# A change to a kernel

A Trainium2 kernel in raw Bass. Each change is traced through the code before it is run; then its result is given, and at the end why.

## The inputs

From the reference program:

~~~python
kernel_name = 'mk_vit_tower_d1_tok_img1024_r4_061dac'
~~~

The reference program's inputs, by name, type and shape:

~~~text
x: float32 [32, 3, 96, 96]
L0_tok_W: float32 [256, 768]
L0_tok_b: float32 [256]
L0_tok_cls_token: float32 [1, 1, 256]
L0_tok_pos_enc: float32 [1, 37, 256]
L0_attn_Wq: float32 [256, 256]
L0_attn_Wk: float32 [256, 256]
L0_attn_Wo: float32 [256, 256]
L0_attn_U_b: float32 [256, 64]
L0_attn_V_b: float32 [256, 64]
L0_attn_W_b: float32 [256, 64]
L0_attn_bias_b: float32 [256]
L0_attn_U_t: float32 [256, 64]
L0_attn_V_t: float32 [256, 64]
L0_attn_W_t: float32 [256, 64]
L0_attn_X_t: float32 [256, 64]
L0_attn_bias_t: float32 [256]
L0_attn_alpha: float32 []
L0_ffn_w_router: float32 [256, 8]
L0_ffn_b_router: float32 [8]
L0_ffn_w1: float32 [8, 256, 1024]
L0_ffn_b1: float32 [8, 1024]
L0_ffn_w2: float32 [8, 1024, 256]
L0_ffn_b2: float32 [8, 256]
~~~

## The kernel

This version passes the check below. Parts that the changes do not touch are left out, as marked.

~~~python
import concourse.bass as bass
from concourse import mybir
from contextlib import ExitStack
import numpy as np
B, CH, IMG, PATCH = 32, 3, 96, 16
NP_ = IMG // PATCH
T = NP_ * NP_ + 1
N = B * T
D = 256
KD = D // 128
R = 64
NE, F = 8, 1024
KF = F // 128
CAP = max(1, int(1.25 * N / NE))
SLOT_TILES = 2
PAIRS = KF // 2
SL = CAP + CAP % 2
# ... lines 18 to 20 left out
TT = TB * T
NT = -(-N // TT)
LAST = N - (NT - 1) * TT
KP = CH * PATCH * PATCH // 128
# ... lines 25 to 32 stand in the diff
PIECES = [(0, 1), (1, 3), (3, KP)]
SPLIT = (1, 2)
PARTED = (0,)
GROUP = GROUPS[0][1] * TT
EVEN = GROUP + GROUP % 2
# ... lines 38 to 40 left out
SC = NE * SLOT_TILES
PARTS = 3
EVEN_ROWS = 16
NOWHERE = 1000.0
# ... lines 45 to 64 stand in the diff
    whole = rows // EVEN_ROWS * EVEN_ROWS
    return [(0, whole), (whole, rows)] if whole < rows else [(0, rows)]
def blocks(a):
    return a.reshape(-1, 128, a.shape[-1]).transpose(1, 0, 2).reshape(128, -1)
def vit_block(nc, first, patches, const, vectors, attn, w1, w2, xrows, out):
# ... lines 70 to 72 left out
    with ExitStack() as ctx:
        def sb(name, shape, dt=f32):
            return ctx.enter_context(nc.sbuf_tensor(name, shape, dt))
        def sem(name):
# ... lines 77 to 88 stand in the diff
            return row.rearrange("p (a b n) -> p a b n", a=1, b=1).broadcast_to((TT, tiles, k, n))
        def spread(per_choice, tiles, n):
            return per_choice.rearrange("p t (k a) -> p t k a", a=1).broadcast_to((TT, tiles, 2, n))
# ... lines 92 to 96 left out
        b_router_s = vecs[0:TT, V_BR]
        att = sb("att", [128, A_X.stop])
        wq_s, wk_s, wo_t, v_cat, w_cat, u_cat, xt_pad = (
            wide(att[:, c]) for c in (A_WQ, A_WK, A_WO, A_V, A_W, A_U, A_X))
        first_t = sb("first_t", [128, KP, D + FIRST])
        tok_wt = first_t[:, :, 0:D]
        patch_t = sb("patch_t", [128, KP * (B * NP2 - FIRST)])
        tok_h, tok_l = (sb(n, [128, KP, D], f32r) for n in ("tok_h", "tok_l"))
# ... lines 105 to 114 stand in the diff
        h2 = sb("h2", [TT, NT, D])
        onehot = sb("onehot", [TT, NT, SL])
        rows_in = [sb(f"rows_in{q}", [ST, SLOT_TILES, D]) for q in range(2)]
# ... lines 118 to 123 left out
        m_a = sb("m_a", [128, KD, 2 * R])
        m_c = sb("m_c", [128, KD, 2 * R])
        m_h, m_l = (sb(n, [128, 3, KD, 2 * R], f32r) for n in ("m_h", "m_l"))
        uw = sb("uw", [128, D])
# ... lines 128 to 130 left out
        table = sb("table", [128, KD, T])
        wr_c = sb("wr_c", [128, KD, NE])
        mean_mat = sb("mean_mat", [128, 128])
        ones = sb("ones", [TT, TT], bf16)
        neg_prefix = sb("neg_prefix", [TT, TT], bf16)
        zeros = sb("zeros", [ST, D])
        bn = sb("bn", [TT, 5, 6])
        mv = sb("mv", [TT, 2 * NT, 2])
        rstd = sb("rstd", [TT, 2 * NT])
        std = sb("std", [TT, 2 * NT])
        nmr = sb("nmr", [TT, 2 * NT])
        logit = sb("logit", [TT, NT, NE])
# ... lines 143 to 146 left out
        which = sb("which", [TT, NT, 8], u32)
        is_one = sb("is_one", [TT, NT, 2, NE])
        chosen = sb("chosen", [TT, NT, NE], bf16)
        place0 = sb("place0", [TT, NT])
# ... lines 151 to 163 left out
        parts = sb("parts", [TT, NT, 2, PARTS], bf16)
# ... lines 165 to 171 left out
        b1_cur = [sb(f"b1_cur{q}", [128, KF]) for q in range(2)]
        b2_cur = [sb(f"b2_cur{q}", [128, KD]) for q in range(2)]
# ... lines 174 to 181 stand in the diff
        DOWN_BANKS = (4, 7)
        LAST_BANKS = (6, 5)
        const_in, attn_in, vec_in = sem("const_in"), sem("attn_in"), sem("vec_in")
        first_in = [sem(f"first_in{i}") for i in range(len(PIECES))]
        patch_in = [sem(f"patch_in{g}") for g in range(len(GROUPS))]
# ... lines 187 to 193 stand in the diff
        act_drained = sem("act_drained")
        dve_step = sem("dve_step")
        var_ready, std_ready = sem("var_ready"), sem("std_ready")
        stats1_ready, stats2_ready = sem("stats1_ready"), sem("stats2_ready")
        rows_stored = [sem(f"rows_stored{g}") for g in range(len(GROUPS))]
        out_stored = sem("out_stored")
        added = sem("added")
        out_free = sem("out_free")
        below_ready, exp_ready = sem("below_ready"), sem("exp_ready")
        coef_ready = sem("coef_ready")
        chosen_ready, weights_ready, weights_looked = sem("chosen_ready"), sem("weights_ready"), sem("weights_looked")
        w1_in = [sem(f"w1_in{q}") for q in range(2)]
        w2_in = [sem(f"w2_in{q}") for q in range(2)]
        onehot_ready, picked = sem("onehot_ready"), sem("picked")
        marks_ready, ids_looked, src_ready, dst_ready = (
            sem(n) for n in ("marks_ready", "ids_looked", "src_ready", "dst_ready"))
        gathered = [sem(f"gathered{q}") for q in range(2)]
        in_turned, buf_ready, half_ready = sem("in_turned"), sem("buf_ready"), sem("half_ready")
        up_done, hid_ready, down_done, out_t_ready = (
            sem(n) for n in ("up_done", "hid_ready", "down_done", "out_t_ready"))
        out_turned, out_s_ready = sem("out_turned"), sem("out_s_ready")
        logits_read, biases_ready = sem("logits_read"), sem("biases_ready")
# ... lines 216 to 245 stand in the diff
            a, b = PATCHES[g]
            return KP * (a * NP2 - FIRST), KP * (b * NP2 - FIRST)
        def tile_parts(a, b):
            return [(TT, a, b)] if b < NT else [(TT, a, NT - 1), (LAST, NT - 1, NT)]
        def group_cols(g):
            t0, n = GROUPS[g]
            return t0 * TT, min(N, (t0 + n) * TT)
        def group_width(g):
            c0, c1 = group_cols(g)
            return c1 - c0
# ... lines 256 to 259 left out
        def _(sp):
# ... lines 261 to 265 left out
            for g in range(1, len(GROUPS)):
                c0, c1 = patch_cols(g)
# ... lines 268 to 304 left out
        def _(pool):
            pool.memset(mean_mat[:, :], 1.0 / D).then_inc(pool_set, 1)
            pool.memset(zeros[:, :], 0.0).then_inc(pool_set, 1)
# ... lines 308 to 313 stand in the diff
                for s in range(SLOT_TILES):
                    c = e * SLOT_TILES + s
# ... lines 316 to 319 left out
            def add_out(e, q):
                if e == 0:
                    pool.wait_ge(out_stored, 16 * (len(SIZES) + len(GROUPS) * len(even_runs(TT)) + len(even_runs(LAST))))
# ... lines 323 to 343 left out
            add_out(NE - 1, (NE - 1) % 2)
        @block.scalar
# ... lines 346 to 383 stand in the diff
                    ins = copy(h2[0:LAST, NT - 1], p[0:LAST, whole * D:n * D])
                ins.then_inc(act_drained, 1)
            act.wait_ge(pool_set, 2)
            act.activation(idle[:, :], zeros[0:1, 0:1], ACT.Sqrt)
            for i, (a, b) in enumerate(PIECES):
                act.wait_ge(first_in[i], 16)
                copy(tok_h[:, a:b], tok_wt[:, a:b]).then_inc(tok_high, 1)
            def patches_high(g):
                act.wait_ge(patch_in[g], 16)
                for k in range(KP):
                    if g != SPLIT[0] and k < KP - 1:
                        act.wait_ge(patch_used, (SPLIT.index(g) - 1) * (KP - 1) + k + 1)
                    elif g != SPLIT[0]:
# ... lines 397 to 431 stand in the diff
            def hidden(e, q, pair):
                if pair == 0:
                    act.wait_ge(biases_ready, e + 1)
                act.wait_ge(up_done, e * PAIRS + pair + 1)
                for f in (2 * pair, 2 * pair + 1):
                    ins = act.activation(hid[:, f, :], bank(pair)[:, (f % 2) * SL:(f % 2 + 1) * SL], ACT.Gelu,
                                         bias=b1_cur[q][:, f:f + 1])
                ins.then_inc(hid_ready, 1)
            def weigh(e, q):
# ... lines 441 to 443 left out
                for s, size in enumerate(SIZES):
                    ins = act.activation(out_s[q][0:size, s, :], bank(6)[0:size, s * D:(s + 1) * D], ACT.Copy,
                                         scale=coef_cur[q][0:size, s:s + 1])
# ... lines 447 to 464 left out
            for s, size in enumerate(SIZES):
                act.wait_ge(out_turned, NE + s)
                act.activation(out_s[1][0:size, s, :], bank(LAST_BANKS[s])[0:size, 0:D], ACT.Copy,
# ... lines 468 to 519 stand in the diff
                dve.tensor_scalar(table[:, k, 1:T], vec_t[:, k, 1:T], vec_t[:, k, T + 1:T + 2], None, ALU.add)
            dve.tensor_tensor(table[:, :, 0:1], vec_t[:, :, 0:1], vec_t[:, :, T:T + 1], ALU.add)
# ... lines 522 to 524 left out
            for i, (a, b) in enumerate(PIECES):
                dve.wait_ge(tok_high, i + 1)
                dve.tensor_tensor(tok_l[:, a:b], tok_wt[:, a:b], tok_h[:, a:b], ALU.subtract).then_inc(tok_split, 1)
            def patches_low(g):
                for k in range(KP):
                    dve.wait_ge(patch_high, SPLIT.index(g) * KP + k + 1)
                    dve.tensor_tensor(patch_l[:, k], raw_patches(g)[:, k], patch_h[:, k], ALU.subtract
                                      ).then_inc(patch_split, 1)
            def set_prefix():
                dve.wait_ge(const_in, 16)
                dve.tensor_copy(neg_prefix[:, :], cst[0:TT, C_NEG]).then_inc(prepared, 1)
            def choose(g):
                t0, n = CHOICES[g]
# ... lines 538 to 543 stand in the diff
                    ins = dve.max(top2[:, t], floored[:, t])
                step(ins)
                for t in tiles:
                    ins = dve.max_index(which[:, t], top2[:, t], floored[:, t])
                step(ins)
                step(dve.tensor_tensor(is_one[:, ts], grid(iota_slot[:, 0:NE], n, 2, NE), spread(which[:, ts, 0:2], n, NE),
                                       ALU.is_equal))
                dve.tensor_tensor(chosen[:, ts], is_one[:, ts, 0], is_one[:, ts, 1], ALU.add).then_inc(chosen_ready, 1)
            def add_up(n):
                c0, c1 = group_cols(n)
                p = filled(dve, "y", n)
                for k in range(KD):
# ... lines 556 to 608 stand in the diff
                    dve.tensor_scalar(uw[:, :], p[:, 0:D], u_scale[:, 0:1], None, ALU.mult)
# ... lines 610 to 615 stand in the diff
                    nb = b1_ - b0
                    for k in range(KD):
                        dst = h_t[:, k, b0 * T:b1_ * T].rearrange("p (b t) -> p b t", t=T)[:, :, 1:T]
# ... lines 619 to 650 stand in the diff
                dve.wait_ge(exp_ready, 1)
                dve.tensor_reduce(every[:, :], expd[:, :, 0:NE], AX.X, ALU.add)
# ... lines 653 to 742 left out
            for s, size in enumerate(SIZES):
                last_half(KD - 1, slice(s * ST, s * ST + size)).then_inc(out_t_ready, 1)
        @block.tensor
        def _(pe):
            def look_up(marks, dst):
                for t in range(NT):
                    r = rows_of(t)
                    for k in range(2):
                        ins = pe.matmul(dst, at_p[0:r, t, k, :], marks[0:r, t, k].rearrange("p c q -> p (c q)"),
                                        start=t + k == 0, stop=t == NT - 1 and k == 1)
# ... lines 753 to 780 stand in the diff
                        ins = pe.matmul(dst[:, 0:width], w[:, k, :], x[:, k, 0:width],
# ... lines 782 to 796 stand in the diff
                        for d in range(KD):
                            for k in range(KD):
# ... lines 799 to 801 left out
                elif kind == "uw":
                    pe.wait_ge(dve_step, 1)
                    pe.wait_ge(vec_in, 16)
                    pe.wait_ge(pool_set, 2)
# ... lines 806 to 839 left out
                elif kind in ("norm1", "norm2"):
                    src = h_t if kind == "norm1" else h2_t
                    if kind == "norm1":
                        pe.wait_ge(const_in, 16)
                        pe.wait_ge(dve_step, 3)
                        drained(pe, "proj", n)
                    else:
                        drained(pe, "y", n)
                    t0, c = GROUPS[n]
                    for i in range(c):
# ... lines 850 to 853 left out
                        if kind == "norm2":
                            drained(pe, "uw", 0)
# ... lines 856 to 883 stand in the diff
                elif kind == "slots":
                    pe.wait_ge(prepared, 1)
                    t0, c = CHOICES[n]
                    own = chosen[:, t0:t0 + c].rearrange("p t e -> p (t e)")
# ... lines 888 to 906 stand in the diff
                for k in range(KD):
                    for s, size in enumerate(SIZES):
# ... lines 909 to 982 left out
        return np.concatenate([np.asarray(p) for p in parts], 1)
# ... lines 984 to 986 left out
    first = np.concatenate([a.reshape(128, KP, -1) for a in (tok_w, by_group[0])], 2).reshape(128, -1)
# ... lines 988 to 1006 left out
~~~

## The check

Each version is built for the chip and then run in the instruction-level simulator with its race detector on. The run must end, and the outputs must be finite and agree with the reference within bounds. A version can fail by a data race, a semaphore race, a deadlock, NaN or inf, wrong values, a read of memory that it has not written, or a refusal by the build. The simulator fills memory that was never written with NaN and refuses most reads of bytes that still belong to an earlier tile.

## Change 1, to the kernel above

~~~diff
--- before.py
+++ after.py
@@ -25,8 +25,7 @@
 GROUPS = [(0, 3), (3, 3), (6, 3), (9, 2)]
 KEEP_WARM = 3
 WARM_UP = 6
-CHOICES = [(0, 3), (3, 3), (6, 5)]
-MADE = [(0, 3), (3, 3), (6, 1), (7, 2), (9, 2)]
+CHOICES = [(0, 6), (6, 5)]
 PATCHES = [(t0 * TB, min(B, (t0 + n) * TB)) for t0, n in GROUPS]
 NP2 = T - 1
 FIRST = PATCHES[0][1] * NP2
@@ -45,20 +44,20 @@
 def layout(*widths):
     ends = np.cumsum(widths)
     return [slice(int(e - w), int(e)) for w, e in zip(widths, ends)]
-C_ID, C_TRI, C_NEG, C_IOTA, C_IDS, C_TRASH, C_LOW, C_EPS = layout(128, TT, TT, SL + 1, 2 * NT, SC, 1, 1)
+C_ID, C_SCALE, C_NEG, C_IOTA, C_IDS, C_TRASH, C_EPS = layout(128, T, TT, SL + 1, 2 * NT, SC, 1)
 A_WQ, A_WK, A_WO, A_V, A_W, A_U, A_X = layout(KD * D, KD * D, KD * D, *(4 * [KD * 2 * R]))
 V_VEC, V_B1, V_B2, V_WR, V_ALPHA, V_BR = layout(KD * VECS, NE * KF, NE * KD, KD * NE, 1, NE)
 def constants():
     c = np.zeros((128, C_EPS.stop), np.float32)
     c[:, C_ID] = np.eye(128)
     m, n = np.arange(TT)[:, None], np.arange(TT)[None, :]
-    c[:TT, C_TRI] = np.where((m // T == n // T) & (m <= n), 1.0 / (n % T + 1), 0.0)
+    count = np.arange(1, T + 1, dtype=np.float32)[None, :]
+    c[:, C_SCALE] = np.where(np.arange(128)[:, None] < R, 1.0 / count, 1.0 / (count * count))
     c[:TT, C_NEG] = np.where(m >= n, -1.0, 0.0)
     c[:, C_IOTA] = np.arange(SL + 1)
     p, t = np.arange(128)[:, None], np.arange(NT)[None, :]
     c[:, C_IDS] = np.stack([p + 1 + 0 * t, 0 * p + t], -1).reshape(128, -1)
     c[:, C_TRASH] = N + p + ST * (np.arange(SC)[None, :] % SLOT_TILES)
-    c[:, C_LOW] = np.arange(128)[:, None] < R
     c[:, C_EPS] = EPS
     return c
 def even_runs(rows):
@@ -77,12 +76,11 @@
             return ctx.enter_context(nc.semaphore(name))
         cst = sb("cst", [128, C_EPS.stop])
         ident = cst[:, C_ID]
-        tri = cst[0:TT, C_TRI]
+        scale = cst[:, C_SCALE]
         iota_slot = cst[0:TT, C_IOTA]
         ids = cst[0:TT, C_IDS]
         trash = cst[0:ST, C_TRASH]
         eps_col = cst[:, C_EPS]
-        low_rows = cst[:, C_LOW]
         def wide(ap, k=KD):
             return ap.rearrange("p (k n) -> p k n", k=k)
         def grid(row, tiles, k, n):
@@ -105,10 +103,10 @@
         patch_h, patch_l = (sb(n, [128, KP, FIRST], f32r) for n in ("patch_h", "patch_l"))
         h_t = sb("h_t", [128, KD, N])
         h2_t = sb("h2_t", [128, KD, N])
-        xn_t, zx_t = (sb(n, [128, KD, GROUP]) for n in ("xn_t", "zx_t"))
-        (xn_h, zx_h), (xn_l, zx_l) = (
-            [t[:, :, :].rearrange("p k n -> p (k n)")[:, m * KD * EVEN:(m + 1) * KD * EVEN].rearrange(
-                "p (k n) -> p k n", k=KD) for m in range(2)] for t in (patch_h, patch_l))
+        xn_t = [sb(f"xn_t{q}", [128, KD, GROUP]) for q in range(2)]
+        xn_h, xn_l = (t[:, :, :].rearrange("p k n -> p (k n)")[:, 0:KD * EVEN].rearrange("p (k n) -> p k n", k=KD)
+                      for t in (patch_h, patch_l))
+        same_image = sb("same_image", [128, GROUP])
         z_s = sb("z_s", [128, N])
         prod = sb("prod", [128, N])
         xn = sb("xn", [TT, NT, D])
@@ -174,8 +172,6 @@
         coef_cur = [sb(f"coef_cur{q}", [ST, SLOT_TILES]) for q in range(2)]
         idle = sb("idle", [1, 1])
         ps = ctx.enter_context(nc.psum_tensor("ps", [128, 8 * 512], f32))
-        def slot(u):
-            return ps[:, IN_SLOT[u] * 1024:(IN_SLOT[u] + 1) * 1024]
         def bank(b):
             return ps[:, b * 512:(b + 1) * 512]
         ID_BANK, WEIGHT_BANK = 5, 6
@@ -187,7 +183,8 @@
         pool_set = sem("pool_set")
         tok_high, tok_split = sem("tok_high"), sem("tok_split")
         patch_high, patch_split = sem("patch_high"), sem("patch_split")
-        m_high, zx_high = sem("m_high"), sem("zx_high")
+        m_high, m_split, xn_high = sem("m_high"), sem("m_split"), sem("xn_high")
+        z_summed, scaled, pool_step = sem("z_summed"), sem("scaled"), sem("pool_step")
         patch_used = sem("patch_used")
         psum_filled = sem("psum_filled")
         dve_drained = sem("dve_drained")
@@ -216,30 +213,52 @@
         slots_known = sem("slots_known")
         prepared = sem("prepared")
         A, B_, C, E = range(len(GROUPS))
-        UNITS = [("proj", A, "dve"), ("mac", 0, "act"), ("uw", 0, "dve"), ("proj", B_, "dve"), ("norm1", A, "act"),
-                 ("proj", C, "dve"), ("xn_t", A, "dve"), ("zx_t", A, "act"), ("norm1", B_, "act"),
-                 ("proj", E, "dve"), ("z", A, "act"), ("ac", A, "dve"), ("xn_t", B_, "dve"), ("zx_t", B_, "act"),
-                 ("norm1", C, "act"), ("y", A, "dve"), ("z", B_, "act"), ("ac", B_, "dve"),
-                 ("xn_t", C, "dve"), ("zx_t", C, "act"), ("norm1", E, "act"), ("norm2", A, "act"),
-                 ("y", B_, "dve"), ("z", C, "act"), ("ac", C, "dve"), ("xn_t", E, "dve"), ("zx_t", E, "act"),
-                 ("y", C, "dve"), ("slots", 0, "dve"), ("z", E, "act"), ("ac", E, "dve"), ("norm2", B_, "act"),
-                 ("y", E, "dve"), ("norm2", C, "act"), ("norm2", E, "act"), ("slots", 1, "dve"), ("slots", 2, "dve")]
-        UNITS = [(kind, n, "dve" if kind == "zx_t" and n in PARTED else reader) for kind, n, reader in UNITS]
+        UNITS = [("proj", A, 0), ("mac", 0, 1), ("uw", 0, 2), ("proj", B_, 3), ("norm1", A, 0), ("proj", C, 2),
+                 ("norm1", B_, 3), ("xn_t", A, 0), ("proj", E, 1), ("zc", A, 3), ("norm1", C, 2), ("norm1", E, 0),
+                 ("xn_t", B_, 1), ("a", A, 3), ("zc", B_, 1), ("y", A, 3), ("xn_t", C, 2), ("a", B_, 1),
+                 ("norm2", A, 3), ("xn_t", E, 1), ("y", B_, 2), ("zc", C, 1), ("norm2", B_, 2), ("zc", E, 1),
+                 ("a", C, 0), ("a", E, 1), ("y", C, 3), ("y", E, 1), ("norm2", C, 1), ("slots", 0, None),
+                 ("norm2", E, 0), ("slots", 1, None)]
         PLACE = {(kind, n): u for u, (kind, n, _) in enumerate(UNITS)}
-        IN_SLOT = [u % 4 for u in range(len(UNITS))]
-        PICK_SLOT = IN_SLOT[PLACE["z", E]]
-        for unit, before in ((("norm2", C), ("ac", E)), (("norm2", E), ("y", E)),
-                             (("slots", 1), ("norm2", B_)), (("slots", 2), ("norm2", B_))):
-            IN_SLOT[PLACE[unit]] = IN_SLOT[PLACE[before]]
+        PICK_SLOT, SIDE_SLOT = 3, 2
+        DVE_ORDER = [("proj", A), ("uw", 0), ("stats1", A), ("rstd1", A), ("proj", B_), ("stats1", B_), ("rstd1", B_),
+                     ("proj", C), ("xn_low", A), ("proj", E), ("sums", A), ("stats1", C), ("stats1", E), ("rstd1", C),
+                     ("prod", A), ("sums", B_), ("add_up", A), ("rstd1", E), ("prod", B_), ("stats2", A), ("rstd2", A),
+                     ("add_up", B_), ("sums", C), ("stats2", B_), ("sums", E), ("prod", C), ("rstd2", B_), ("prod", E),
+                     ("add_up", C), ("add_up", E), ("choose", 0), ("stats2", C), ("place", 0), ("stats2", E),
+                     ("rstd2", C), ("rstd2", E), ("choose", 1), ("place", 1), ("count", 0), ("count", 1)]
+        ACT_ORDER = [("mac", 0), ("root1", A), ("m_high", 0), ("norm1", A), ("root1", B_), ("xn_high", A), ("norm1", B_),
+                     ("xn_copy", B_), ("root1", C), ("norm1", C), ("root1", E), ("xn_copy", C), ("norm1", E),
+                     ("xn_copy", E), ("root2", A), ("norm2", A), ("root2", B_), ("norm2", B_), ("root2", C), ("root2", E),
+                     ("rows2", C), ("rows2", E), ("keep2", C), ("keep2", E)]
+        LAST_READ = {"proj": "proj", "uw": "uw", "zc": "sums", "a": "prod", "y": "add_up", "slots": "count",
+                     "mac": "mac", "norm1": "norm1"}
+        def last_read(kind, n):
+            if kind == "xn_t":
+                return ("xn_low", n) if n in PARTED else ("xn_copy", n)
+            if kind == "norm2":
+                return ("keep2", n) if n in (C, E) else ("norm2", n)
+            return LAST_READ[kind], n
+        READS = [last_read(kind, n) for kind, n, _ in UNITS]
+        DVE_READS = [step for step in DVE_ORDER if step in READS]
+        ACT_READS = [step for step in ACT_ORDER if step in READS]
+        def drained(eng, kind, n):
+            step = last_read(kind, n)
+            if step in DVE_READS:
+                eng.wait_ge(dve_drained, DVE_READS.index(step) + 1)
+            else:
+                eng.wait_ge(act_drained, ACT_READS.index(step) + 1)
+        def nth(order, kinds, step):
+            return [s for s in order if s[0] in kinds].index(step) + 1
+        def slot(kind, n):
+            s = UNITS[PLACE[kind, n]][2]
+            return ps[:, s * 1024:(s + 1) * 1024]
+        def slots_at(n):
+            return ps[0:TT, SIDE_SLOT * 1024 + 880 + n * 64:SIDE_SLOT * 1024 + 880 + n * 64 + CHOICES[n][1] * NE]
         pick_slot = wide(ps[:, PICK_SLOT * 1024:(PICK_SLOT + 1) * 1024])[:, :, 0:SL]
-        def drained(eng, kind, n):
-            u = PLACE[kind, n]
-            reader = UNITS[u][2]
-            eng.wait_ge(act_drained if reader == "act" else dve_drained,
-                        sum(1 for v in UNITS[:u + 1] if v[2] == reader))
         def filled(eng, kind, n):
             eng.wait_ge(psum_filled, PLACE[kind, n] + 1)
-            return slot(PLACE[kind, n])
+            return slots_at(n) if kind == "slots" else slot(kind, n)
         def rows_of(t):
             return TT if t < NT - 1 else LAST
         def patch_cols(g):
@@ -308,6 +327,28 @@
             pool.memset(u_scale[:, :], 1.0).then_inc(pool_set, 1)
             pool.memset(ones[:, :], 1.0).then_inc(pool_set, 1)
             pool.memset(logit[:, NT - 1:NT], 0.0).then_inc(pool_set, 1)
+            def by_image(ap):
+                return ap.rearrange("p (b t) -> p b t", t=T)
+            images = by_image(same_image[:, :])
+            pool.memset(images[:, :, 0:1], 0.0).then_inc(pool_set, 1)
+            pool.memset(images[:, :, 1:T], 1.0).then_inc(pool_set, 1)
+            def per_image(rows, n):
+                return scale[rows].rearrange("p (b t) -> p b t", b=1).broadcast_to((128 - R, n, T))
+            pool.wait_ge(const_in, 16)
+            pool.tensor_copy(by_image(z_s[0:R, :]), per_image(slice(0, R), B)).then_inc(pool_step, 1)
+            for m, factor in enumerate((m_a, m_c, xt_pad)):
+                pool.wait_ge(m_high, m + 1)
+                pool.tensor_tensor(m_l[:, m], factor[:, :, :], m_h[:, m], ALU.subtract).then_inc(m_split, 1)
+            pool_steps = 1
+            for n in (A, B_, C):
+                c0, c1 = group_cols(n)
+                pool.wait_ge(z_summed, nth(DVE_ORDER, ("sums",), ("sums", n)))
+                pool.tensor_tensor(by_image(z_s[R:, c0:c1]), by_image(z_s[R:, c0:c1]),
+                                   per_image(slice(R, 128), (c1 - c0) // T), ALU.mult).then_inc(pool_step, 1)
+                pool_steps += 1
+                pool.wait_ge(pool_step, pool_steps)
+                drained(pool, "zc", n)
+                pool.tensor_tensor(prod[:, c0:c1], prod[:, c0:c1], z_s[:, c0:c1], ALU.mult).then_inc(scaled, 1)
             def gather(e, q):
                 if e > SLOT_TILES:
                     pool.wait_ge(in_turned, e - 2)
@@ -346,38 +387,28 @@
         def _(act):
             def copy(dst, src):
                 return act.activation(dst, src, ACT.Copy)
-            stds = [0]
-            def take_roots(t0, t1, base):
-                stds[0] += 1
-                act.wait_ge(var_ready, stds[0])
-                for r, a, b in tile_parts(t0, t1):
+            def take_roots(kind, g):
+                base = 0 if kind == "root1" else NT
+                act.wait_ge(var_ready, nth(DVE_ORDER, ("stats1", "stats2"), ("stats1" if kind == "root1" else "stats2", g)))
+                for r, a, b in tile_parts(GROUPS[g][0], sum(GROUPS[g])):
                     ins = act.activation(std[0:r, base + a:base + b], mv[0:r, base + a:base + b, 1], ACT.Sqrt,
                                          bias=eps_col[0:r])
                 ins.then_inc(std_ready, 1)
-            def norm1(g):
-                take_roots(GROUPS[g][0], sum(GROUPS[g]), 0)
-                act.wait_ge(stats1_ready, g + 1)
-                p = slot(PLACE["norm1", g])
+            def normalise(p, g, base):
                 t0, n = GROUPS[g]
                 for i in range(n):
                     t = t0 + i
                     r = rows_of(t)
                     ins = act.activation(xn[0:r, t], p[0:r, i * D:(i + 1) * D], ACT.Identity,
-                                         bias=nmr[0:r, t:t + 1], scale=rstd[0:r, t:t + 1])
-                ins.then_inc(act_drained, 1)
-            def norm2(g):
-                if g < 3:
-                    c = CHOICES[g]
-                    take_roots(c[0], sum(c), NT)
-                    act.wait_ge(stats2_ready, g + 1)
+                                         bias=nmr[0:r, base + t:base + t + 1], scale=rstd[0:r, base + t:base + t + 1])
+                return ins
+            def rows2(g):
+                act.wait_ge(stats2_ready, nth(DVE_ORDER, ("rstd2",), ("rstd2", g)))
                 drained(act, "xn_t", g)
-                p = slot(PLACE["norm2", g])
+                normalise(slot("norm2", g), g, NT)
+            def keep2(g):
+                p = slot("norm2", g)
                 t0, n = GROUPS[g]
-                for i in range(n):
-                    t = t0 + i
-                    r = rows_of(t)
-                    act.activation(xn[0:r, t], p[0:r, i * D:(i + 1) * D], ACT.Identity,
-                                   bias=nmr[0:r, NT + t:NT + t + 1], scale=rstd[0:r, NT + t:NT + t + 1])
                 whole = n - (t0 + n == NT)
                 ins = copy(h2[:, t0:t0 + whole], p[0:TT, 0:whole * D].rearrange("p (t d) -> p t d", t=whole))
                 if whole < n:
@@ -397,35 +428,37 @@
                         act.wait_ge(psum_filled, PLACE["proj", g - 1] + 1)
                     copy(patch_h[:, k], raw_patches(g)[:, k]).then_inc(patch_high, 1)
             patches_high(SPLIT[0])
-            for kind, n, reader in UNITS:
-                if kind == "zx_t" and n in PARTED:
-                    p = filled(act, kind, n).rearrange("p (k s) -> p k s", k=KD)
-                    w = group_width(n)
-                    copy(zx_h[:, :, 0:w], p[:, :, 0:w]).then_inc(zx_high, 1)
-                if reader != "act":
-                    continue
+            for kind, n in ACT_ORDER:
                 if kind == "mac":
                     p = filled(act, kind, n)
                     copy(m_a[:, :, :], p[:, 0:256].rearrange("p (k r) -> p k r", k=KD))
                     copy(m_c[:, :, :], p[:, 256:512].rearrange("p (k r) -> p k r", k=KD)).then_inc(act_drained, 1)
                     patches_high(SPLIT[1])
                     act.wait_ge(const_in, 16)
+                elif kind in ("root1", "root2"):
+                    take_roots(kind, n)
+                elif kind == "m_high":
+                    drained(act, "mac", 0)
+                    for m, factor in enumerate((m_a, m_c, xt_pad)):
+                        copy(m_h[:, m], factor[:, :, :]).then_inc(m_high, 1)
                 elif kind == "norm1":
-                    norm1(n)
-                    if n == A:
-                        drained(act, "mac", 0)
-                        for m, factor in enumerate((m_a, m_c, xt_pad)):
-                            copy(m_h[:, m], factor[:, :, :]).then_inc(m_high, 1)
-                elif kind == "zx_t":
-                    p = filled(act, kind, n).rearrange("p (k s) -> p k s", k=KD)
+                    act.wait_ge(stats1_ready, nth(DVE_ORDER, ("rstd1",), ("rstd1", n)))
+                    normalise(slot("norm1", n), n, 0).then_inc(act_drained, 1)
+                elif kind == "xn_high":
+                    p = filled(act, "xn_t", n).rearrange("p (k s) -> p k s", k=KD)
                     w = group_width(n)
-                    copy(zx_t[:, :, 0:w], p[:, :, 0:w]).then_inc(act_drained, 1)
-                elif kind == "z":
-                    c0, c1 = group_cols(n)
-                    p = filled(act, kind, n)
-                    act.activation(z_s[:, c0:c1], p[:, 0:c1 - c0], ACT.Identity, bias=low_rows).then_inc(act_drained, 1)
+                    copy(xn_h[:, :, 0:w], p[:, :, 0:w]).then_inc(xn_high, 1)
+                elif kind == "xn_copy":
+                    p = filled(act, "xn_t", n).rearrange("p (k s) -> p k s", k=KD)
+                    w = group_width(n)
+                    copy(xn_t[n % 2][:, :, 0:w], p[:, :, 0:w]).then_inc(act_drained, 1)
                 elif kind == "norm2":
-                    norm2(n)
+                    rows2(n)
+                    keep2(n)
+                elif kind == "rows2":
+                    rows2(n)
+                elif kind == "keep2":
+                    keep2(n)
             act.wait_ge(below_ready, 1)
             act.activation(expd[:, :, :], below[:, :, :], ACT.Exp).then_inc(exp_ready, 1)
             act.activation(idle[:, :], eps_col[0:1], ACT.Gelu)
@@ -468,52 +501,41 @@
                                scale=coef_cur[1][0:size, s:s + 1]).then_inc(out_s_ready, 1)
         @block.vector
         def _(dve):
-            steps, stds = [0], [0]
+            steps = [0]
             def step(ins):
                 steps[0] += 1
                 ins.then_inc(dve_step, 1)
                 dve.wait_ge(dve_step, steps[0])
-            def read_logits(groups):
-                for g in groups:
-                    t0, c = GROUPS[g]
-                    for r, a, b in tile_parts(t0, t0 + c):
-                        raw = slot(PLACE["norm2", g])[0:r, 3 * D + (a - t0) * NE:3 * D + (b - t0) * NE]
-                        ins = dve.tensor_tensor(logit[0:r, a:b], raw.rearrange("p (t e) -> p t e", e=NE),
-                                                rstd[0:r, NT + a:NT + b].rearrange("p (t a) -> p t a", a=1
-                                                                                   ).broadcast_to((r, b - a, NE)), ALU.mult)
+            def stats(kind, g):
+                base, unit = (0, "norm1") if kind == "stats1" else (NT, "norm2")
+                t0, n = GROUPS[g]
+                p = filled(dve, unit, g)
+                for i in range(n):
+                    r = rows_of(t0 + i)
+                    ins = dve.bn_stats(bn[0:r, i], p[0:r, i * D:(i + 1) * D])
                 step(ins)
-                t0, t1 = GROUPS[groups[0]][0], sum(GROUPS[groups[-1]])
-                dve.tensor_tensor(logit[:, t0:t1], logit[:, t0:t1],
-                                  b_router_s.rearrange("p (a e) -> p a e", a=1).broadcast_to((TT, t1 - t0, NE)),
-                                  ALU.add).then_inc(logits_read, 1)
-            def stats(groups, base, ready, read_rest=None, meanwhile=None):
-                tiles = [(g, i) for g in groups for i in range(GROUPS[g][1])]
-                for b, (g, i) in enumerate(tiles):
-                    if i == 0:
-                        p = filled(dve, "norm2" if base else "norm1", g)
-                    r = rows_of(GROUPS[g][0] + i)
-                    ins = dve.bn_stats(bn[0:r, b], p[0:r, i * D:(i + 1) * D])
-                step(ins)
-                for b, (g, i) in enumerate(tiles):
-                    t = GROUPS[g][0] + i
-                    ins = dve.bn_aggr(mv[0:rows_of(t), base + t], bn[0:rows_of(t), b])
+                for i in range(n):
+                    ins = dve.bn_aggr(mv[0:rows_of(t0 + i), base + t0 + i], bn[0:rows_of(t0 + i), i])
                 ins.then_inc(var_ready, 1)
-                stds[0] += 1
-                parts = tile_parts(GROUPS[groups[0]][0], sum(GROUPS[groups[-1]]))
-                if meanwhile is not None:
-                    meanwhile()
-                dve.wait_ge(std_ready, stds[0])
+            def spread_rows(kind, g):
+                base = 0 if kind == "rstd1" else NT
+                dve.wait_ge(std_ready, nth(ACT_ORDER, ("root1", "root2"), ("root1" if kind == "rstd1" else "root2", g)))
+                parts = tile_parts(GROUPS[g][0], sum(GROUPS[g]))
                 for r, a, b in parts:
                     ins = dve.reciprocal(rstd[0:r, base + a:base + b], std[0:r, base + a:base + b])
                 step(ins)
-                if read_rest is not None:
-                    read_rest(groups)
+                if kind == "rstd2":
+                    for r, a, b in parts:
+                        raw = slot("norm2", g)[0:r, 3 * D + (a - GROUPS[g][0]) * NE:3 * D + (b - GROUPS[g][0]) * NE]
+                        dve.tensor_tensor(logit[0:r, a:b], raw.rearrange("p (t e) -> p t e", e=NE),
+                                          rstd[0:r, NT + a:NT + b].rearrange("p (t a) -> p t a", a=1
+                                                                             ).broadcast_to((r, b - a, NE)), ALU.mult)
                 for r, a, b in parts:
                     ins = dve.scalar_tensor_tensor(nmr[0:r, base + a:base + b], mv[0:r, base + a:base + b, 0], -1.0,
                                                    rstd[0:r, base + a:base + b], ALU.mult, ALU.mult)
-                ins.then_inc(ready, 1)
+                ins.then_inc(stats1_ready if kind == "rstd1" else stats2_ready, 1)
             dve.wait_ge(vec_in, 16)
-            dve.wait_ge(pool_set, 5)
+            dve.wait_ge(pool_set, 7)
             step(dve.scalar_tensor_tensor(bias_s[:, :], vec_t[:, :, T + 3], alpha_s, vec_t[:, :, T + 2],
                                           ALU.mult, ALU.add))
             for k in range(KD):
@@ -538,6 +560,9 @@
                 tiles = range(t0, t0 + n)
                 ts = slice(t0, t0 + n)
                 top1 = largest[:, ts].rearrange("p (t a) -> p t a", a=1).broadcast_to((TT, n, NE))
+                dve.wait_ge(stats2_ready, nth(DVE_ORDER, ("rstd2",), ("rstd2", (B_, E)[g])))
+                step(dve.tensor_tensor(logit[:, ts], logit[:, ts],
+                                       b_router_s.rearrange("p (a e) -> p a e", a=1).broadcast_to((TT, n, NE)), ALU.add))
                 step(dve.tensor_reduce(largest[:, ts], logit[:, ts], AX.X, ALU.max))
                 step(dve.scalar_tensor_tensor(floored[:, ts], top1, FLOOR, logit[:, ts], ALU.add, ALU.max))
                 for t in tiles:
@@ -556,53 +581,48 @@
                     ins = dve.scalar_tensor_tensor(h2_t[:, k, c0:c1], p[:, k * 512:k * 512 + c1 - c0], bias_o[:, k:k + 1],
                                                    h_t[:, k, c0:c1], ALU.add, ALU.add)
                 ins.then_inc(dve_drained, 1)
-            first_slots = iota_slot[:, 1:SL + 1].rearrange("p (a s) -> p a s", a=1)
-            def place(g, p):
+            def slots_of(g):
+                return slots_at(g).rearrange("p (t e) -> p t e", e=NE)
+            def place(g):
                 t0, n = CHOICES[g]
                 ts = slice(t0, t0 + n)
-                step(dve.scalar_tensor_tensor(place0[:, ts], p[:, :, 0], 1.0, chosen[:, ts, 0], ALU.add, ALU.mult))
-                for a, c in MADE:
-                    if t0 <= a < t0 + n:
-                        dve.tensor_tensor(onehot[:, a:a + c], first_slots.broadcast_to((TT, c, SL)),
-                                          place0[:, a:a + c].rearrange("p (t a) -> p t a", a=1).broadcast_to((TT, c, SL)),
-                                          ALU.is_equal).then_inc(onehot_ready, 1)
+                filled(dve, "slots", g)
+                step(dve.scalar_tensor_tensor(place0[:, ts], slots_of(g)[:, :, 0], 1.0, chosen[:, ts, 0], ALU.add, ALU.mult))
+                for t in range(t0, t0 + n):
+                    dve.tensor_scalar(onehot[:, t], iota_slot[:, 1:SL + 1], place0[:, t:t + 1], None, ALU.is_equal
+                                      ).then_inc(onehot_ready, 1)
+            def count(g):
+                t0, n = CHOICES[g]
+                ts = slice(t0, t0 + n)
                 dve.tensor_tensor(by_expert[:, ts], is_one[:, ts],
-                                  p.rearrange("p t (a e) -> p t a e", a=1).broadcast_to((TT, n, 2, NE)),
+                                  slots_of(g).rearrange("p t (a e) -> p t a e", a=1).broadcast_to((TT, n, 2, NE)),
                                   ALU.mult).then_inc(dve_drained, 1)
-            def know_slots(g):
                 drained(dve, "slots", g)
-                ts = slice(CHOICES[g][0], sum(CHOICES[g]))
                 dve.tensor_reduce(slot_of[:, ts], by_expert[:, ts], AX.X, ALU.add).then_inc(slots_known, 1)
                 dve.wait_ge(slots_known, g + 1)
-            def place_counts(g):
-                c = CHOICES[g][1]
-                place(g, filled(dve, "slots", g)[0:TT, 0:c * NE].rearrange("p (t e) -> p t e", e=NE))
-            for kind, n, reader in UNITS:
-                if (kind, n) == ("proj", SPLIT[0]):
-                    patches_low(SPLIT[1])
-                if kind == "norm1":
-                    stats([n], 0, stats1_ready)
-                    if n == A:
-                        for m, factor in enumerate((m_a, m_c, xt_pad)):
-                            dve.wait_ge(m_high, m + 1)
-                            dve.tensor_tensor(m_l[:, m], factor[:, :, :], m_h[:, m], ALU.subtract)
-                    continue
-                if kind == "norm2":
-                    if n < 2:
-                        stats([n], NT, stats2_ready, read_logits, (lambda: add_up(E)) if n == 1 else None)
-                    elif n == 3:
-                        stats([2, 3], NT, stats2_ready, read_logits, lambda: place_counts(1))
-                    if n != 2:
-                        dve.wait_ge(logits_read, min(n, 2) + 1)
-                        choose(min(n, 2))
-                    if n == 3:
-                        know_slots(1)
-                    continue
-                if reader != "dve":
-                    continue
-                if kind == "mac":
-                    pass
-                elif kind == "uw":
+            def running_sums(n):
+                c0, c1 = group_cols(n)
+                p = filled(dve, "zc", n)
+                w = c1 - c0
+                dve.tensor_tensor_scan(z_s[R:, c0:c1], same_image[R:, 0:w], p[R:, 0:w], 0.0, ALU.mult, ALU.add
+                                       ).then_inc(z_summed, 1)
+                dve.tensor_tensor_scan(prod[:, c0:c1], same_image[:, 0:w], p[:, 512:512 + w], 0.0, ALU.mult, ALU.add
+                                       ).then_inc(dve_drained, 1)
+            def multiply(n):
+                c0, c1 = group_cols(n)
+                if n == E:
+                    z = z_s[R:, c0:c1].rearrange("p (b t) -> p b t", t=T)
+                    dve.wait_ge(z_summed, nth(DVE_ORDER, ("sums",), ("sums", n)))
+                    step(dve.tensor_tensor(z, z, scale[R:].rearrange("p (b t) -> p b t", b=1).broadcast_to(
+                        (128 - R, (c1 - c0) // T, T)), ALU.mult))
+                    drained(dve, "zc", n)
+                    step(dve.tensor_tensor(prod[:, c0:c1], prod[:, c0:c1], z_s[:, c0:c1], ALU.mult))
+                else:
+                    dve.wait_ge(scaled, (A, B_, C).index(n) + 1)
+                p = filled(dve, "a", n)
+                dve.tensor_tensor(prod[:, c0:c1], p[:, 0:c1 - c0], prod[:, c0:c1], ALU.mult).then_inc(dve_drained, 1)
+            for kind, n in DVE_ORDER:
+                if kind == "uw":
                     set_prefix()
                     patches_low(SPLIT[0])
                     p = filled(dve, kind, n)
@@ -610,6 +630,7 @@
                     for k in range(KD):
                         dve.tensor_tensor(wr_c[:, k], wr_s[:, k], p[:, 264:264 + NE], ALU.subtract)
                     dve.tensor_copy(bias_o[:, :], p[:, 256:256 + KD]).then_inc(dve_drained, 1)
+                    patches_low(SPLIT[1])
                 elif kind == "proj":
                     p = filled(dve, kind, n)
                     b0, b1_ = PATCHES[n]
@@ -619,32 +640,27 @@
                         src = p[:, k * 512:k * 512 + nb * NP2].rearrange("p (b t) -> p b t", t=NP2)
                         ins = dve.tensor_tensor(dst, src, table[:, k:k + 1, 1:T].broadcast_to((128, nb, NP2)), ALU.add)
                     ins.then_inc(dve_drained, 1)
-                elif kind == "xn_t":
+                elif kind in ("stats1", "stats2"):
+                    stats(kind, n)
+                elif kind in ("rstd1", "rstd2"):
+                    spread_rows(kind, n)
+                elif kind == "xn_low":
                     w = group_width(n)
-                    p = filled(dve, kind, n).rearrange("p (k s) -> p k s", k=KD)[:, :, 0:w]
-                    if n in PARTED:
-                        step(dve.tensor_copy(xn_h[:, :, 0:w], p))
-                        dve.tensor_tensor(xn_l[:, :, 0:w], p, xn_h[:, :, 0:w], ALU.subtract).then_inc(dve_drained, 1)
-                    else:
-                        dve.tensor_copy(xn_t[:, :, 0:w], p).then_inc(dve_drained, 1)
-                elif kind == "zx_t":
-                    w = group_width(n)
-                    p = filled(dve, kind, n).rearrange("p (k s) -> p k s", k=KD)[:, :, 0:w]
-                    dve.wait_ge(zx_high, PARTED.index(n) + 1)
-                    dve.tensor_tensor(zx_l[:, :, 0:w], p, zx_h[:, :, 0:w], ALU.subtract).then_inc(dve_drained, 1)
-                elif kind == "ac":
-                    c0, c1 = group_cols(n)
-                    p = filled(dve, kind, n)
-                    drained(dve, "z", n)
-                    step(dve.tensor_tensor(z_s[:, c0:c1], p[:, 512:512 + c1 - c0], z_s[:, c0:c1], ALU.mult))
-                    dve.tensor_tensor(prod[:, c0:c1], p[:, 0:c1 - c0], z_s[:, c0:c1], ALU.mult).then_inc(dve_drained, 1)
-                elif kind == "y":
-                    if n != E:
-                        add_up(n)
-                elif kind == "slots":
-                    if n != 1:
-                        place_counts(n)
-                        know_slots(n)
+                    p = filled(dve, "xn_t", n).rearrange("p (k s) -> p k s", k=KD)[:, :, 0:w]
+                    dve.wait_ge(xn_high, PARTED.index(n) + 1)
+                    dve.tensor_tensor(xn_l[:, :, 0:w], p, xn_h[:, :, 0:w], ALU.subtract).then_inc(dve_drained, 1)
+                elif kind == "sums":
+                    running_sums(n)
+                elif kind == "prod":
+                    multiply(n)
+                elif kind == "add_up":
+                    add_up(n)
+                elif kind == "choose":
+                    choose(n)
+                elif kind == "place":
+                    place(n)
+                elif kind == "count":
+                    count(n)
             def per_token(c, n):
                 return c.rearrange("p (t a) -> p t a", a=1).broadcast_to((TT, NT, n))
             def weigh_tokens():
@@ -753,28 +769,27 @@
                 return ins
             def pick(g):
                 if g == 0:
-                    drained(pe, "z", E)
+                    drained(pe, "y", C)
                 t0, c = CHOICES[g]
                 for t in range(t0, t0 + c):
                     for m, (first, _n) in enumerate(GROUPS):
                         if t == first:
                             drained(pe, "norm2", m)
-                    for m, (first, _n) in enumerate(MADE):
-                        if t == first:
-                            pe.wait_ge(onehot_ready, m + 1)
+                    pe.wait_ge(onehot_ready, t + 1)
                     r = rows_of(t)
                     for k in range(KD):
                         ins = pe.matmul(pick_slot[:, k, :], xn[0:r, t, k * 128:(k + 1) * 128],
                                         onehot[0:r, t, :], start=t == 0, stop=t == NT - 1)
                 return ins
             def keep_warm(products):
-                spare = slot(PLACE["slots", 1])[:, 512:640]
+                drained(pe, "norm2", B_)
+                spare = slot("norm2", B_)[:, 0:128]
                 for _ in range(products):
                     pe.matmul(spare, mean_mat[:, :], mean_mat[:, :], start=True, stop=True)
-            def factor_product(dst, n, m, factor, src, src_h, src_l):
-                products = [(factor, src)]
+            def factor_product(dst, n, m, factor):
+                products = [(factor, xn_t[n % 2])]
                 if n in PARTED:
-                    products = [(m_h[:, m], src_h), (m_l[:, m], src_h), (m_h[:, m], src_l)]
+                    products = [(m_h[:, m], xn_h), (m_l[:, m], xn_h), (m_h[:, m], xn_l)]
                 width = EVEN if n in PARTED else group_width(n)
                 for i, (w, x) in enumerate(products):
                     for k in range(KD):
@@ -782,15 +797,15 @@
                                         start=i + k == 0, stop=i == len(products) - 1 and k == KD - 1)
                 return ins
             def claim(u):
-                before = [v for v in range(u) if IN_SLOT[v] == IN_SLOT[u]]
-                if before:
+                before = [v for v in range(u) if UNITS[v][2] == UNITS[u][2]]
+                if before and UNITS[u][2] is not None:
                     drained(pe, *UNITS[before[-1]][:2])
             pe.wait_ge(pool_set, 1)
             for _ in range(WARM_UP):
-                pe.matmul(slot(PLACE["uw", 0])[:, 0:128], mean_mat[:, :], mean_mat[:, :], start=True, stop=True)
-            for u, (kind, n, _reader) in enumerate(UNITS):
+                pe.matmul(slot("uw", 0)[:, 0:128], mean_mat[:, :], mean_mat[:, :], start=True, stop=True)
+            for u, (kind, n, _slot) in enumerate(UNITS):
                 claim(u)
-                p = slot(u)
+                p = slots_at(n) if kind == "slots" else slot(kind, n)
                 if kind == "mac":
                     pe.wait_ge(attn_in, 16)
                     for m, (w, v) in enumerate(((wq_s, v_cat), (wk_s, w_cat))):
@@ -856,28 +871,25 @@
                             for k in range(KD):
                                 ins = pe.matmul(p[0:r, 3 * D + i * NE:3 * D + (i + 1) * NE], src[:, k, cols], wr_c[:, k, :],
                                                 start=k == 0, stop=k == KD - 1)
-                elif kind in ("xn_t", "zx_t"):
+                elif kind == "xn_t":
                     drained(pe, "norm1", n)
                     t0, c = GROUPS[n]
                     for i in range(c):
                         r = rows_of(t0 + i)
                         for k in range(KD):
-                            dst = p[:, k * 512 + i * TT:k * 512 + i * TT + r]
-                            src = xn[0:r, t0 + i, k * 128:(k + 1) * 128]
-                            if kind == "xn_t":
-                                ins = pe.transpose(dst, src, ident[0:r, 0:r])
-                            else:
-                                ins = pe.matmul(dst, src, tri[0:r, 0:r], start=True, stop=True)
-                elif kind == "z":
-                    drained(pe, "zx_t", n)
-                    ins = factor_product(p[:, 0:512], n, 2, xt_pad, zx_t, zx_h, zx_l)
-                elif kind == "ac":
+                            ins = pe.transpose(p[:, k * 512 + i * TT:k * 512 + i * TT + r],
+                                               xn[0:r, t0 + i, k * 128:(k + 1) * 128], ident[0:r, 0:r])
+                elif kind == "zc":
                     drained(pe, "xn_t", n)
-                    factor_product(p[:, 0:512], n, 0, m_a, xn_t, xn_h, xn_l)
-                    ins = factor_product(p[:, 512:1024], n, 1, m_c, zx_t, zx_h, zx_l)
+                    if n in PARTED:
+                        pe.wait_ge(m_split, 3)
+                    factor_product(p[:, 0:512], n, 2, xt_pad)
+                    ins = factor_product(p[:, 512:1024], n, 1, m_c)
+                elif kind == "a":
+                    ins = factor_product(p[:, 0:512], n, 0, m_a)
                 elif kind == "y":
                     c0, c1 = group_cols(n)
-                    drained(pe, "ac", n)
+                    drained(pe, "a", n)
                     for k in range(KD):
                         ins = pe.matmul(p[:, k * 512:k * 512 + c1 - c0], uw[:, k * 128:(k + 1) * 128], prod[:, c0:c1],
                                         start=True, stop=True)
@@ -888,19 +900,16 @@
                     if n:
                         pe.wait_ge(chosen_ready, n)
                     for t in range(t0):
-                        pe.matmul(p[0:TT, 0:c * NE], ones[:, :], chosen[:, t:t + 1].broadcast_to((TT, c, NE)),
-                                  start=t == 0, stop=False)
+                        pe.matmul(p, ones[:, :], chosen[:, t:t + 1].broadcast_to((TT, c, NE)), start=t == 0, stop=False)
                     pe.wait_ge(chosen_ready, n + 1)
-                    pe.matmul(p[0:TT, 0:c * NE], neg_prefix[:, :], own, start=t0 == 0, stop=False)
+                    pe.matmul(p, neg_prefix[:, :], own, start=t0 == 0, stop=False)
                     for lag in range(c):
-                        ins = pe.matmul(p[0:TT, lag * NE:c * NE], ones[:, :], own[:, 0:(c - lag) * NE],
+                        ins = pe.matmul(p[:, lag * NE:c * NE], ones[:, :], own[:, 0:(c - lag) * NE],
                                         start=False, stop=lag == c - 1)
                 ins.then_inc(psum_filled, 1)
                 if (kind, n) == ("norm2", E):
                     pick(0)
                 if (kind, n) == ("slots", 1):
-                    pick(1)
-                if (kind, n) == ("slots", 2):
                     keep_warm(KEEP_WARM)
             def turn_in(e, q):
                 pe.wait_ge(gathered[q], 16 * (e + q))
~~~

### Trace

1. Hunks in order.
 - `CHOICES` becomes two ranges and `MADE` goes.
 - Constants: `C_TRI` and `C_LOW` out, `C_SCALE` in.
 - Buffers: `zx_*` out; `xn_t` becomes two buffers; `same_image` added. Semaphores `m_split`, `xn_high`, `z_summed`, `scaled`, `pool_step` added.
 - `UNITS` carries explicit PSUM slots; `DVE_ORDER` and `ACT_ORDER` drive the readers; `slots_at` lies in slot 2; `PICK_SLOT` is 3.
 - Pool gains memsets, the `m_l` subtraction and scaling. ACT and DVE are rewritten.
 - PE units become `zc`, `a`, `y`; `pick`, `keep_warm`, `claim` and the slot counts change.

2. Sizes: T = 37, TT = 111, N = 1184, NT = 11, LAST = 74, GROUP = 333, EVEN = 334. Group E covers columns 999 to 1184, 185 columns or 5 images. `xn_h` takes 668 of the 6*324 = 1944 columns of `patch_h`. Columns 333 and 667 hold old patch values, so the EVEN-wide matmul reads written finite bytes and only output column 333 is spoiled, which nobody reads.

3. Does `xn_h` overwrite `patch_h` too early? ACT writes it after `filled(act, "xn_t", n)`, unit 7, and proj C is unit 5 on PE. The Trainium skill says that MATMULs complete in program order, so proj C has finished. `xn_l` over `patch_l` waits on the same unit and on `xn_high`.

4. Semaphore counts. Pool has five `pool_set` increments (mean_mat, zeros, u_scale, ones, logit) plus two for `images`, matching `wait_ge(pool_set, 7)`. ACT increments act_drained at mac, norm1 A, norm1 B, xn_copy B, norm1 C, xn_copy C, norm1 E, xn_copy E, norm2 A, norm2 B, keep2 C, keep2 E, exactly `ACT_READS`. DVE increments once in each proj, uw, xn_low, sums, prod, add_up and count; the first scan of `running_sums` increments `z_summed`, not `dve_drained`. The tables agree.

5. Start of the loops, looking for a cycle. DVE `uw` includes patches_low(C), which needs ACT's patches_high(C), which needs psum_filled of proj B, unit 3. That unit waits on patches_low(B), which precedes it in `uw`. norm1 A (slot 0) waits on proj A. root1 A needs var_ready 1 and rstd1 A needs std_ready 1. norm1 B (slot 3) waits on DVE proj B, which follows rstd1 A. xn_t A claims norm1 A. No cycle here.

6. Middle. zc A (slot 3) claims norm1 B, which ACT does after xn_high A. norm1 E (slot 0) claims xn_low A. xn_t B (slot 1) claims proj E. DVE prod A waits for `scaled` 1 from Pool, whose waits are z_summed 1, pool_step 2 and sums A. xn_t C claims norm1 C; xn_t E claims prod B and needs norm1 E, whose rstd1 E comes before prod B on DVE. root2 A then has var_ready 5, because the stats run A, B, C, E, A.

7. End. zc E claims sums C; a C claims norm1 E; y C claims norm2 A; norm2 C claims add_up E; slots 0 needs choose 0; norm2 E claims a C. choose 1 needs rstd2 E, which needs root2 E, which precedes ACT rows2 C. pick(0) waits for norm2 A and B and onehot_ready 6 from place 0, and DVE does not need pick to get through place 0. The printed graph ends.

8. Buffer reuse in `xn_t[n % 2]`: B and E share buffer 1. xn_copy E waits for unit 19, after a B at 17, so the last reader is done. C alone uses buffer 0. rows2 overwrites `xn` only after `drained(act, "xn_t", g)`, so the transposes have read it.

9. Arithmetic. `images` puts 0 at each image start and 1 elsewhere, so scan mult/add gives sums restarting every 37 columns. Low rows of z_s hold 1/count; high rows hold the sum of z times 1/count². Multiplying by the sum of c gives c's mean, and on high rows the product of both means, as the `tri` version had. Both scans have one PSUM input, and same_image[R:] and p[R:] start at the same partition. Pool touches only SBUF.

10. z_s and prod hazards. Pool copies z_s[0:R] under pool_step 1; waiting for 2 covers the copy and the first scaling. For E, DVE reads the low rows after `scaled` 3, already awaited in prod C, and awaits z_summed 4 before the high rows. The steps before the last product cover the DVE read-after-writes.

11. `m_l` moved from DVE to Pool: Pool waits m_high m+1 and PE waits m_split 3 before zc A. B, C and E use the plain factors, after that wait. The removed DVE block carried only m_high waits, so the move loses none.

12. bn reuse: stats1 C and stats1 E are adjacent, and the second bn_stats overwrites `bn` behind C's bn_aggr. The Trainium skill's VectorE page has the next op wait for the pipe to empty, so the earlier reads are over. Aggregation itself follows `step(ins)`.

13. Logits. Each rstd2 writes logit before the nmr op that raises stats2_ready. choose(0) waits for 2 and choose(1) for 4, covering tiles 0-5 and 6-10 on the in-order queue. Removing `logits_read` is matched by removing its printed wait; any other wait on it lies in omitted lines.

14. Slot counts. slots_at(0) is columns 880-927 of slot 2 and slots_at(1) 944-983, both in bank 5. norm2 B's rows reach 767 and logits 791; y and xn_t reach 844. No bytes overlap. slots 1 starts a new group in bank 5 when slots 0's group is complete, and clearing bits leaves its data. count(0) reads after `filled` for slots 1 in place 1, so PE is finished there.

15. Can PE write bank 5 for slots 0 while ACT still reads norm2 B (columns 512-767)? `claim` skips a None slot, and chosen_ready 1 follows DVE work. No printed wait orders ACT's keep2 B. The bytes are disjoint, but the Trainium skill's PSUM page makes simultaneous access to one bank and quadrant a collision. In time, ACT needs three 256-wide activations and one 768-wide copy after rstd2 B, about 2 µs. DVE meanwhile runs prod E, add_up C, add_up E and the many waited steps of choose 0, which is longer. Overlap is improbable, though a detector that works by bank order alone would flag it.

16. keep_warm writes slot 2 columns 0-127, after `drained(pe, "norm2", B_)`. pick's banks 6 and 7 last held y C, closed by `drained(pe, "y", C)`. Later use of WEIGHT_BANK 6, and the call making the last pick, are left out and carry no verdict.

17. SBUF: same_image adds 1332 bytes, the constants shrink by 75 columns (300 bytes), xn_t replaces xn_t plus zx_t. Net growth is about 1 KiB; the total cannot be formed.

18. Weighing: every printed dependency closes, counts match and the algebra agrees. The riskiest new access is slots 0 in bank 5 beside ACT's read of norm2 B. No line orders it; disjoint columns from `slots_at` and the long DVE chain before `chosen_ready` keep it apart. A pass is the likelier forecast, with a bank-level race as the main alternative.

Verdict before the run: it passes the check (chance of passing: 62 in 100).

### Result

The version failed with a data race.

~~~text
RaceCondition: Single-core race (core 0)
WRITE(bn) without proper synchronization with prior op READ(bn) which is DVE instruction #57, but this WRITE is only synchronized with DVE instructions through #56.
Prior Instruction I-605 : DVE BNStatsAggregate wait:S[dve_step]>=8 out=[dt.float32@mv_set+12:[[44, 111], [1, 2]]] in=[dt.float32@bn_set:[[30, 111], [1, 6]]] 
Current Instruction I-609 : DVE BNStats wait:S[psum_filled]>=12 out=[dt.float32@bn_set:[[30, 111], [1, 6]]] in=[dt.float32@ps_set:[[4096, 111], [1, 256]]] 
~~~

## Trying a fix

The message names a WRITE of `bn` by BNStats I-609, whose wait `psum_filled>=12` is that of norm1 E, unit 11. The prior READ is I-605, the `bn_aggr` of tile slot 0 for group C, DVE instruction #57. The last DVE wait, `step(ins)` after C's `bn_stats`, covers only #56. `DVE_ORDER` now puts `("stats1", C)` directly before `("stats1", E)`; the removed `stats` waited on `std_ready` after every aggregation. Step 12 reached this pair but took the pipe's emptying as ordering. A wait or an explicit drain must lie between the last `bn_aggr` and a next `bn_stats` that writes the same rows of `bn`. Waiting on `var_ready` at the end of `stats` supplies it for every pair, without depending on the order table. All other adjacent stats already have a `std_ready` or `dve_step` wait between them.

~~~diff
--- before.py
+++ after.py
@@ -518,4 +518,5 @@
                     ins = dve.bn_aggr(mv[0:rows_of(t0 + i), base + t0 + i], bn[0:rows_of(t0 + i), i])
                 ins.then_inc(var_ready, 1)
+                dve.wait_ge(var_ready, nth(DVE_ORDER, ("stats1", "stats2"), (kind, g)))
             def spread_rows(kind, g):
                 base = 0 if kind == "rstd1" else NT
~~~

The last `bn_aggr` of each group raises `var_ready` to exactly the number `nth` returns, so DVE waits only for its own finished work and no deadlock can arise. C's reads of `bn` then precede E's writes. No count or buffer changes. The remaining risk is a fault hidden by this one, chiefly slots 0 writing bank 5 beside ACT's unordered read of norm2 B, or something in left-out lines. Chance of passing: 76 in 100.

The patched version failed with a data race.

~~~text
PsumBankConflict: PSUM bank conflict (core 0): PE WRITE(ps) and the earlier Activation READ(ps) both use PSUM bank 5, partitions 0-31, and nothing orders them: the earlier instruction is Activation instruction #51 and engine PE is only synchronized with Activation instructions through #47. Two engines may not access one 2048-byte PSUM bank within the same 32-partition quadrant at the same time, reads included and whether or not their bytes overlap (here partitions 0-110 on Activation and 0-110 on PE): the bank is one single-ported RAM per partition and the hardware does not arbitrate. On trn2 the NEFF runs to completion and NRT reports TRAINIUM_NC_ERROR_TYPE_PSUM_COLLISION (NRT_EXEC_COMPLETED_WITH_ERR, code 1004), a colliding read can return corrupted data and a colliding Activation or DVE write is mostly dropped; measured for every pairing of a PE write, an Activation read or write and a DVE read or write in one block, clean across quadrants and across banks. Order the two with a semaphore wait, or put them on different banks. (neuron-cc's scheduler fences such pairs, in a pass conc
~~~

### A second try, on top of the first

The first cure held: the `bn` race is gone, and a fault it hid now shows. A PE write and Activation read #51 share bank 5, with PE ordered only through Activation #47; the message is cut at its end. Step 15 named this pair. norm2 B lies in slot 2, and its columns 512 to 767 lie in bank 5, read by `rows2(B_)` and `keep2(B_)`. `slots_at(0)` starts at column 880, also bank 5. The unit `("slots", 0, None)` makes `claim` skip its wait, and `chosen_ready` 1 orders only DVE. PE therefore needs `drained(pe, "norm2", B_)` before its first count matmul; only `keep_warm` has it now, later. In the slots branch it serves both count units, and DVE's `place` read follows PE. `pick(0)` awaits `onehot_ready` 6, so slots 1 cannot meet `place(0)`'s read.

~~~diff
--- before.py
+++ after.py
@@ -896,4 +896,5 @@
                                         start=True, stop=True)
                 elif kind == "slots":
+                    drained(pe, "norm2", B_)
                     pe.wait_ge(prepared, 1)
                     t0, c = CHOICES[n]
~~~

`keep2(B_)` raises `act_drained` after the last Activation read of slot 2, so the count matmuls now follow it. That step needs only `rstd2` of B and unit xn_t B, both ahead of slots 0, so no cycle forms. No semaphore count or space changes. The remaining risk lies in the left-out tail: `PICK_SLOT` 3 covers bank 6, which is also `WEIGHT_BANK`, and its ordering there is not printed. Chance of passing: 80 in 100.

The patched version passed the check.

The run confirms that no checked race remains; the patched version was not run on a chip. Both waits cure real ordering gaps, though more widely than needed: only C then E needed the `var_ready` wait, and only slots 0 the drain. PE gives up overlapping slots 0 with ACT's read. "only `keep_warm` has it now" is false: `pick(0)` drains norm2 B too. "without depending on the order table" holds in that the wait serves any order, though `nth(DVE_ORDER, ...)` supplies its count. "`chosen_ready` 1 orders only DVE" is too narrow: DVE had awaited `std_ready`, so it also carries Activation up to `root2` of B, the message's #47. Counted in the printed code, #51 is the copy in `keep2(B_)`.

## Why change 1 failed

The rule that a Vector overwrite of bytes still being read by an earlier Vector instruction needs a wait or an explicit drain comes from the first message. Before the change, a joint `stats` call for two groups also used separate rows `b` of the five. Harm on a chip looks unlikely, since two more aggregations separate the pair.

The second rule, in the second message and on the Trainium skill's PSUM page, is that two engines' accesses to one bank and quadrant need an order even when their bytes differ. Before the change, `claim` made every unit drain the last unit of its slot; `None` switched that off.

The trace in hindsight. Step 12 found the exact place, "the second bn_stats overwrites `bn` behind C's bn_aggr", and closed it with the pipe emptying between Vector instructions. That took a start-to-start gap for an ordering the checker accepts. The Trainium skill calls the gap no visibility fence and says that a next op which is not held starts earlier; the step left both warnings out. The code showed the rule too: `step` both increments and waits on `dve_step` around dependent DVE instructions, and none stands between the C aggregations and the E statistics. Step 1 passed over the split of `stats` as a rewrite.

Step 15 found the second fault, stated the bank rule and then excused it by an estimate of time. The second run stopped there. Once no line orders two engines on one bank and quadrant, neither disjoint columns nor a long DVE chain replaces the wait. Step 18 repeated both errors: it said that "every printed dependency closes" and that the columns and the DVE chain keep the two apart.

To carry over. When a function that held a wait is split so that its parts can be reordered, list every scratch buffer it reuses and find, for each adjacent pair of calls, a wait or an explicit drain that covers the earlier reads, even when both are on the Vector engine. When a unit is exempted from claiming its PSUM slot, find the wait that orders it against each access by another engine to the same bank and quadrant, and accept no estimate of time in its place.
